# A change to a kernel

A Trainium2 kernel in Tile for eight cores. Each change is traced through the code before it is run; then its result is given, and at the end why.

## The inputs

From the reference program:

~~~python
kernel_name = 'mk_decoder_postln_d1_seqx_r4_1c490b'
~~~

The reference program's inputs, by name, type and shape, before any split over the cores:

~~~text
x: bfloat16 [16, 256, 512]
fside_S2_0: bfloat16 [256]
ctx_2048: bfloat16 [16, 256, 512]
L0_attn_w_norm: bfloat16 [512]
L0_attn_W_in: bfloat16 [2576, 512]
L0_attn_w_conv: bfloat16 [1024, 1, 4]
L0_attn_dt_bias: bfloat16 [16]
L0_attn_A_log: bfloat16 [16]
L0_attn_W_h2i: bfloat16 [1024, 16]
L0_attn_W_out: bfloat16 [512, 1024]
L0_xattn_k: bfloat16 [32, 512]
L0_ffn_W: bfloat16 [512, 512]
L0_ffn_b: bfloat16 [512]
L0_ffn_lora_A: bfloat16 [8, 16, 512]
L0_ffn_lora_B: bfloat16 [8, 512, 16]
L0_ffn_gate_w: bfloat16 [8, 512]
L0_ffn_gate_b: bfloat16 [8]
~~~

## The kernel

This version passes the check below.

~~~python
import numpy as np
import ml_dtypes
import concourse.tile as tile
import concourse.bass as bass
from concourse import mybir
BF = mybir.dt.bfloat16
F32 = mybir.dt.float32
U16 = mybir.dt.uint16
ALU = mybir.AluOpType
ACT = mybir.ActivationFunctionType
N_CORES = 8
def input_shard_spec():
    ax = ("core_a", "core_b", "hbm")
    return {"x": (ax, None, None), "ctx_2048": (ax, None, None)}
def _const_table():
    I = np.eye(128)
    J = I[::-1]
    bo = np.kron(np.eye(8), np.kron(np.ones((8, 8)), np.eye(2)))
    sel16 = np.zeros((128, 256))
    for h in range(16):
        sel16[h, h * 16:(h + 1) * 16] = 1.0
    selx = np.zeros((128, 8, 16))
    for c in range(8):
        selx[:64, c, 2 * c] = 1.0 / 64
        selx[64:, c, 2 * c + 1] = 1.0 / 64
    selT = np.zeros((128, 2, 16))
    for p in range(128):
        for t in range(2):
            selT[p, t, t * 8 + p // 16] = 1.0
    t = np.concatenate([I, selx.reshape(128, -1), selT.reshape(128, -1), J, bo, 2 * I, sel16, np.repeat(I, 2, axis=1)], axis=1)
    return t.astype(ml_dtypes.bfloat16)
def kernel(tc, ins, outs):
    nc = tc.nc
    out = outs[0]
    x_d, ctx_d = ins["x"], ins["ctx_2048"]
    tabn = _const_table()
    ncol = tabn.shape[1]
    tab_d = nc.inline_tensor(tabn, name="ctab")
    iota_d = nc.inline_tensor(np.tile(np.arange(8, dtype=np.float32), (128, 1)), name="iota8")
    kpad_d = nc.dram_tensor("kpad", [32, 640], BF)
    import contextlib
    es = contextlib.ExitStack()
    with es:
        wp = es.enter_context(tc.sbuf_pool(name="w", bufs=1))
        ps = es.enter_context(tc.psum_pool(name="ps", bufs=1))
        BUFS = dict(pj=3, cv=1, mm=1, acc=2, tr=1)
        TAG = dict(pbc="pj", pxi="pj", pz="pj", pdt="pj", pcv="cv", pyi="cv", pga="cv", pxt="mm", pxm="mm", pgr="mm", py="mm", pdr="mm", pgk="mm",
                   pY="pj", pr1="acc", po="acc", pf="pj")
        def psum(name, dt=F32, shape=(128, 512)):
            t = TAG.get(name, "tr")
            return ps.tile(list(shape), dt, name=name, tag=t, bufs=BUFS[t])
        krev = wp.tile([32, 640], BF, name="krev")
        nc.gpsimd.memset(krev[:], 0.0)
        grow = wp.tile([1, 136], BF, name="grow")
        nc.gpsimd.memset(grow[:], 0.0)
        warm = wp.tile([128, 512], BF, name="warm")
        nc.vector.memset(warm[:], 0.0)
        nc.scalar.preload_act_table_set("natural_log_exp_and_others")
        x_sb = wp.tile([128, 4, 512], BF, name="x_sb")
        def ldx(p):
            for b in range(2):
                nc.sync.dma_start(out=x_sb[b:128:2, 2 * p:2 * p + 2, :], in_=x_d[b, 128 * p:128 * p + 128, :].rearrange("(q t) d -> t q d", q=2))
        tab = wp.tile([128, ncol], BF, name="tab")
        wn = wp.tile([128, 512], BF, name="wn")
        WiT = wp.tile([128, 4, 2576], BF, name="WiT")
        Wi = ins["L0_attn_W_in"]
        def wi(a, n):
            nc.sync.dma_start_transpose(out=WiT[:, :, a:a + n], in_=Wi[a:a + n, :])
        ldx(0)
        ldx(1)
        nc.sync.dma_start(out=wn[:], in_=bass.AP(tensor=ins["L0_attn_w_norm"], offset=0, ap=[[0, 128], [1, 512]]))
        nc.sync.dma_start(out=tab[:, 0:288], in_=tab_d[:, 0:288])
        wi(2048, 528)
        dtb = wp.tile([16, 1], BF, name="dtb")
        nc.gpsimd.dma_start(out=dtb[:], in_=ins["L0_attn_dt_bias"][:].unsqueeze(1))
        alog = wp.tile([128, 2], BF, name="alog")
        for t in range(2):
            nc.gpsimd.dma_start(out=alog[:, t:t + 1], in_=bass.AP(tensor=ins["L0_attn_A_log"], offset=8 * t, ap=[[1, 8], [0, 16], [1, 1]]))
        wcv = wp.tile([128, 8, 4], BF, name="wcv")
        nc.gpsimd.dma_start(out=wcv[:], in_=ins["L0_attn_w_conv"].rearrange("(c p) o k -> p c (o k)", p=128))
        wi(1024, 256)
        wi(1280, 256)
        nc.sync.dma_start(out=tab[:, 288:ncol], in_=tab_d[:, 288:ncol])
        wi(1536, 256)
        wi(1792, 256)
        kraw = wp.tile([32, 512], BF, name="kraw")
        nc.sync.dma_start(out=kraw[:], in_=ins["L0_xattn_k"][:, :])
        wi(0, 512)
        wi(512, 512)
        wh = wp.tile([128, 8, 16], BF, name="wh")
        nc.sync.dma_start(out=wh[:], in_=ins["L0_attn_W_h2i"].rearrange("(c p) h -> p c h", p=128))
        ctx = wp.tile([128, 4, 512], BF, name="ctx")
        for b in range(2):
            nc.sync.dma_start(out=ctx[b:128:2], in_=ctx_d[b].rearrange("(q t) d -> t q d", q=4))
        WoT = wp.tile([128, 8, 512], BF, name="WoT")
        nc.sync.dma_start_transpose(out=WoT[:], in_=ins["L0_attn_W_out"][:, :])
        WfT = wp.tile([128, 4, 512], BF, name="WfT")
        GA = wp.tile([128, 4, 144], BF, name="GA")
        I = tab[:, 0:128]
        SELX = tab[:, 128:256].rearrange("p (c m) -> p c m", c=8)
        SELT = tab[:, 256:288].rearrange("p (c m) -> p c m", c=2)
        J = tab[:, 288:416]
        BO = tab[:, 416:544]
        I2 = tab[:, 544:672]
        SEL16 = tab[0:16, 672:928]
        IP = tab[:, 928:1184].rearrange("p (a b) -> p a b", b=2)
        nc.gpsimd.tensor_copy(out=krev[:, 0:512], in_=kraw[:, ::-1])
        nc.sync.dma_start(out=kpad_d[:, :], in_=krev[:])
        tp = es.enter_context(tc.sbuf_pool(name="tp", bufs=3))
        Tg = []
        for g in range(4):
            Tt = tp.tile([128, 8, 512], BF, name="T")
            Tg.append(Tt)
            nc.sync.dma_start(out=Tt[:],
                              in_=bass.AP(tensor=kpad_d, offset=g * 8 * 640, ap=[[1, 128], [640, 8], [1, 512]]))
            if g == 1:
                nc.sync.dma_start_transpose(out=WfT[:], in_=ins["L0_ffn_W"][:, :])
                nc.sync.dma_start_transpose(out=GA[:, :, 0:128], in_=ins["L0_ffn_lora_A"].rearrange("e r d -> (e r) d"))
                skip = wp.tile([128, 4], BF, name="skip")
                for q in range(4):
                    nc.sync.dma_start(out=skip[:, q:q + 1], in_=bass.AP(tensor=ins["fside_S2_0"], offset=64 * q, ap=[[1, 64], [0, 2], [1, 1]]))
                gw = wp.tile([8, 512], BF, name="gw")
                nc.sync.dma_start(out=gw[:], in_=ins["L0_ffn_gate_w"][:, :])
                brow = wp.tile([128, 512], BF, name="brow")
                nc.sync.dma_start(out=brow[:], in_=bass.AP(tensor=ins["L0_ffn_b"], offset=0, ap=[[0, 128], [1, 512]]))
                nc.sync.dma_start(out=grow[:, 128:136], in_=ins["L0_ffn_gate_b"][:].unsqueeze(0))
                lBn = wp.tile([128, 4, 8, 16], BF, name="lBn")
                for t in range(4):
                    nc.sync.dma_start(out=lBn[:, t], in_=ins["L0_ffn_lora_B"][:, t * 128:(t + 1) * 128, :].rearrange("e p r -> p e r"))
                iota = wp.tile([128, 8], F32, name="iota")
                nc.sync.dma_start(out=iota[:], in_=iota_d[:, :])
        ones = wp.tile([1, 128], BF, name="ones")
        nc.vector.memset(ones[:], 1.0)
        mhalf = wp.tile([128, 4], F32, name="mhalf")
        nc.gpsimd.memset(mhalf[:], -0.5)
        pwarm = psum("pwarm")
        for i in range(18):
            nc.tensor.matmul(pwarm[:], warm[:, 0:128], warm[:], start=True, stop=True)
        sp = es.enter_context(tc.sbuf_pool(name="s", bufs=2))
        xnT = wp.tile([128, 4, 2, 2, 128], BF, name="xnT")
        epsr = wp.tile([128, 1], F32, name="epsr")
        nc.vector.memset(epsr[:], 1.1920929e-07)
        def after(a, b):
            tc.add_manual_dep(a.ins, b.ins.name, mybir.DependencyInfo(mybir.DependencyClass.NoSync, mybir.DependencyReason.DATA), reason="order")
        last = {}
        def rms(p):
            ss = sp.tile([128, 2], F32, name="ss")
            pt = psum("ptx", BF, (128, 4, 2, 128))
            xws = []
            for l in range(2):
                junk = sp.tile([128, 512], BF, name="junk", tag="mine0", bufs=1)
                nc.scalar.activation(out=junk[:], in_=x_sb[:, 2 * p + l], func=ACT.Square, accum_out=ss[:, l:l + 1])
                xw = sp.tile([128, 512], BF, name="xw", tag="xx", bufs=4)
                nc.vector.tensor_tensor(out=xw[:], in0=x_sb[:, 2 * p + l], in1=wn[:], op=ALU.mult)
                xws.append(xw)
            lns = sp.tile([128, 2], F32, name="lns")
            nc.scalar.activation(out=lns[:], in_=ss[:], func=ACT.Ln, scale=1.0 / 512, bias=epsr[:])
            rst = sp.tile([128, 2], F32, name="rst")
            last["rms"] = nc.scalar.activation(out=rst[:], in_=lns[:], func=ACT.Exp, scale=-0.5)
            for l in range(2):
                xn = sp.tile([128, 512], BF, name="xn", tag="xx", bufs=4)
                nc.vector.tensor_scalar(out=xn[:], in0=xws[l][:], scalar1=rst[:, l:l + 1], scalar2=None, op0=ALU.mult)
                for kt in range(4):
                    nc.tensor.transpose(pt[:, kt, l], xn[:, kt * 128:(kt + 1) * 128], I)
            nc.vector.tensor_copy(out=xnT[:, :, p], in_=pt[:])
        wcv32 = wp.tile([128, 32], F32, name="wcv32")
        with tc.high_priority():
            rms(0)
        for i in range(4):
            nc.tensor.matmul(pwarm[:], warm[:, 0:128], warm[:], start=True, stop=True)
        rms(1)
        dtb32 = wp.tile([16, 1], F32, name="dtb32")
        nA = wp.tile([128, 2], F32, name="nA")
        dt16 = wp.tile([16, 512], BF, name="dt16")
        dA = wp.tile([128, 2, 2, 128, 2], F32, name="dA")
        def dt_all():
            nc.gpsimd.tensor_copy(out=dtb32[:], in_=dtb[:])
            after(nc.scalar.activation(out=nA[:], in_=alog[:], func=ACT.Exp), last["rms"])
            nc.gpsimd.tensor_scalar(out=nA[:], in0=nA[:], scalar1=-1.0, scalar2=None, op0=ALU.mult)
            pdt = psum("pdt", F32, (128, 512))
            for kt in range(4):
                nc.tensor.matmul(pdt[0:16, :], WiT[:, kt, 2048:2064], xnT[:, kt].rearrange("p a b t -> p (a b t)"), start=(kt == 0), stop=(kt == 3))
            dab = wp.tile([16, 512], F32, name="dab")
            nc.scalar.activation(out=dab[:], in_=pdt[0:16, :], func=ACT.Abs, bias=dtb32[:])
            nc.scalar.activation(out=dab[:], in_=dab[:], func=ACT.Exp, scale=-1.0)
            nc.scalar.activation(out=dab[:], in_=dab[:], func=ACT.Ln, bias=1.0)
            drl = wp.tile([16, 512], F32, name="drl")
            nc.vector.tensor_scalar(out=drl[:], in0=pdt[0:16, :], scalar1=dtb32[:], scalar2=0.0, op0=ALU.add, op1=ALU.max)
            nc.vector.tensor_tensor(out=dt16[:], in0=drl[:], in1=dab[:], op=ALU.add)
            for t in range(2):
                pd = psum("pdr")
                nc.tensor.matmul(pd[:], SEL16[:, t * 128:(t + 1) * 128], dt16[:], start=True, stop=True)
                last["dA"] = nc.scalar.activation(out=dA[:, t].rearrange("p a t b -> p (a t b)"), in_=pd[:], func=ACT.Exp, scale=nA[:, t:t + 1])
        dg = wp.tile([128, 128, 24], BF, name="dg")
        whT = wp.tile([16, 8, 128], BF, name="whT")
        def conv_setup():
            nc.gpsimd.tensor_copy(out=wcv32[:], in_=wcv[:].rearrange("p c k -> p (c k)"))
            wcp = wcv[:, 0:6].rearrange("p c k -> p (c k)").rearrange("p (a b) -> p a b", b=2)
            for h in range(2):
                qs = slice(64 * h, 64 * h + 64)
                nc.vector.tensor_tensor(out=dg[:, qs].rearrange("p m (a b) -> p m a b", b=2), in0=IP[:, qs].unsqueeze(2).broadcast_to([128, 64, 12, 2]),
                                        in1=wcp.unsqueeze(1).broadcast_to([128, 64, 12, 2]), op=ALU.mult)
            pw = psum("pw", BF, (128, 8, 128))
            for c in range(8):
                nc.tensor.transpose(pw[0:16, c], wh[:, c], I)
            nc.scalar.copy(out=whT[:], in_=pw[0:16])
        ctxT = wp.tile([128, 2, 4, 128, 2], BF, name="ctxT")
        ctxR = wp.tile([128, 2, 4, 128, 2], BF, name="ctxR")
        skip32 = wp.tile([128, 4], F32, name="skip32")
        nc.gpsimd.tensor_copy(out=skip32[:], in_=skip[:])
        BOs = wp.tile([128, 4, 128], BF, name="BOs")
        for q in range(4):
            nc.gpsimd.tensor_scalar(out=BOs[:, q], in0=BO, scalar1=skip32[:, q:q + 1], scalar2=None, op0=ALU.mult)
        def ctx_setup(p):
            pc = psum("pc", BF, (128, 4, 2, 128))
            for l in range(2):
                for kt in range(4):
                    nc.tensor.transpose(pc[:, kt, l], ctx[:, 2 * p + l, kt * 128:(kt + 1) * 128], I)
            nc.vector.tensor_copy(out=ctxT[:, p].rearrange("p k t b -> p (k t b)"), in_=pc[:].rearrange("p k l t -> p (k l t)"))
            for hf in range(2):
                pr = psum("pr")
                nc.tensor.matmul(pr[:], J, ctxT[:, p, 2 * hf:2 * hf + 2].rearrange("p k t b -> p (k t b)"), start=True, stop=True)
                nc.scalar.copy(out=ctxR[:, p, 2 * hf:2 * hf + 2].rearrange("p k t b -> p (k t b)"), in_=pr[:])
        lB = wp.tile([128, 512], BF, name="lB")
        def ffn_setup():
            pg = psum("pg", BF, (128, 4, 8))
            for kt in range(4):
                nc.tensor.transpose(pg[:, kt], gw[:, kt * 128:(kt + 1) * 128], tab[0:8, 0:8])
            nc.vector.tensor_copy(out=GA[:, :, 128:136], in_=pg[:])
            pl = psum("pl", BF, (128, 4, 128))
            for t in range(4):
                nc.tensor.transpose(pl[:, t], lBn[:, t].rearrange("p e r -> p (e r)"), I)
            nc.vector.tensor_copy(out=lB[:], in_=pl[:].rearrange("p a b -> p (a b)"))
        xiS = wp.tile([128, 8, 518], BF, name="xiS")
        nc.gpsimd.memset(xiS[:, :, 0:6], 0.0)
        hst = [wp.tile([128, 2, 128, 2], F32, name=f"hst{p}") for p in range(2)]
        kvp = es.enter_context(tc.sbuf_pool(name="kvp", bufs=1))
        st = es.enter_context(tc.sbuf_pool(name="st", bufs=4))
        def layernorm(pb, dst, split=False):
            s6 = st.tile([128, 6], F32, name="s6")
            nc.vector.bn_stats(out=s6[:], in_=pb[:])
            mv = st.tile([128, 2], F32, name="mv")
            nc.vector.bn_aggr(out=mv[:], in_=s6[:])
            rs = st.tile([128, 1], F32, name="rs")
            nc.vector.tensor_scalar(out=rs[:], in0=mv[:, 1:2], scalar1=1e-5, scalar2=None, op0=ALU.add)
            rs2 = st.tile([128, 1], F32, name="rs2")
            nc.gpsimd.tensor_tensor(out=rs2[:], in0=rs[:], in1=mhalf[:, 0:1], op=ALU.pow)
            if split:
                nc.vector.tensor_scalar(out=dst[:, 0:256], in0=pb[:, 0:256], scalar1=mv[:, 0:1], scalar2=rs2[:], op0=ALU.subtract, op1=ALU.mult)
            nm = st.tile([128, 1], F32, name="nm")
            (nc.gpsimd if split else nc.vector).tensor_scalar(out=nm[:], in0=mv[:, 0:1], scalar1=rs2[:], scalar2=-1.0, op0=ALU.mult, op1=ALU.mult)
            h = 256 if split else 0
            nc.scalar.activation(out=dst[:, h:], in_=pb[:, h:], func=ACT.Identity, scale=rs2[:], bias=nm[:])
        def mamba(p):
            xn = xnT[:, :, p].rearrange("p k l t -> p k (l t)")
            BC = []
            for which in range(2):
                pb = psum("pbc", F32, (128, 2, 256))
                for t in range(2):
                    c0 = 2064 + which * 256 + t * 128
                    for kt in range(4):
                        nc.tensor.matmul(pb[:, t], WiT[:, kt, c0:c0 + 128], xn[:, kt], start=(kt == 0), stop=(kt == 3))
                sb = sp.tile([128, 2, 256], BF, name=f"bc{which}")
                nc.scalar.copy(out=sb[:], in_=pb[:])
                BC.append(sb)
            if p == 0:
                dt_all()
                conv_setup()
            pxm = psum("pxm")
            xsl = []
            o0 = 256 * p
            for c2 in range(4):
                pb = psum("pxi", F32, (128, 2, 256))
                for j in range(2):
                    c0 = 1024 + (c2 + 4 * j) * 128
                    for kt in range(4):
                        nc.tensor.matmul(pb[:, j], WiT[:, kt, c0:c0 + 128], xn[:, kt], start=(kt == 0), stop=(kt == 3))
                nc.scalar.copy(out=xiS[:, c2::4, 6 + o0:262 + o0], in_=pb[:])
                xs = sp.tile([128, 2, 256], BF, name="xs", bufs=4)
                xsl.append(xs)
                npe = 2 if c2 < 2 else 1
                pv = psum("pcv", F32, (128, 2, 256))
                for j in range(npe):
                    for k in range(4):
                        nc.tensor.matmul(pv[:, j], dg[:, :, (c2 + 4 * j) * 4 + k], xiS[:, c2 + 4 * j, o0 + 2 * k:o0 + 2 * k + 256], start=(k == 0), stop=(k == 3))
                silus = [nc.scalar.activation(out=xs[:, 0:npe], in_=pv[:, 0:npe], func=ACT.Silu)]
                if npe == 1:
                    c = c2 + 4
                    ca = sp.tile([128, 256], F32, name="ca")
                    nc.vector.tensor_scalar(out=ca[:], in0=xiS[:, c, o0:o0 + 256], scalar1=wcv32[:, c * 4:c * 4 + 1], scalar2=None, op0=ALU.mult)
                    for k in range(1, 4):
                        nc.vector.scalar_tensor_tensor(out=ca[:], in0=xiS[:, c, o0 + 2 * k:o0 + 2 * k + 256], scalar=wcv32[:, c * 4 + k:c * 4 + k + 1],
                                                       in1=ca[:], op0=ALU.mult, op1=ALU.add)
                    silus.append(nc.scalar.activation(out=xs[:, 1], in_=ca[:], func=ACT.Silu))
                if p == 0:
                    for a in silus:
                        after(a, last["dA"])
            for c in range(8):
                nc.tensor.matmul(pxm[0:16, 0:256], SELX[:, c], xsl[c % 4][:, c // 4], start=(c == 0), stop=(c == 7))
            g16 = sp.tile([16, 256], BF, name="g16")
            nc.vector.tensor_tensor(out=g16[:], in0=pxm[0:16, 0:256], in1=dt16[:, 256 * p:256 * p + 256], op=ALU.mult)
            pgr = psum("pgr", F32, (128, 2, 256))
            for t in range(2):
                nc.tensor.matmul(pgr[:, t], SEL16[:, t * 128:(t + 1) * 128], g16[:], start=True, stop=True)
            u = sp.tile([128, 2, 256], F32, name="u", bufs=1)
            nc.vector.tensor_tensor(out=u[:], in0=pgr[:], in1=BC[0][:], op=ALU.mult)
            for t in range(2):
                for b in range(2):
                    init = 0.0 if p == 0 else hst[0][:, t, 127, b:b + 1]
                    nc.vector.tensor_tensor_scan(out=hst[p][:, t, :, b], data0=dA[:, t, p, :, b], data1=u[:, t].rearrange("p (t b) -> p t b", b=2)[:, :, b],
                                                 initial=init, op0=ALU.mult, op1=ALU.add)
            hc = sp.tile([128, 2, 256], BF, name="hc")
            nc.vector.tensor_tensor(out=hc[:], in0=hst[p][:].rearrange("p a t b -> p a (t b)"), in1=BC[1][:], op=ALU.mult)
            py = psum("py")
            for t in range(2):
                nc.tensor.matmul(py[0:16, 0:256], SELT[:, t], hc[:, t], start=(t == 0), stop=(t == 1))
            y16 = sp.tile([16, 256], BF, name="y16")
            nc.scalar.copy(out=y16[:], in_=py[0:16, 0:256])
            zs = sp.tile([128, 8, 256], BF, name="zs")
            yz = zs
            for c2 in range(4):
                pb = psum("pz", F32, (128, 2, 256))
                for j in range(2):
                    c0 = (c2 * 2 + j) * 128
                    for kt in range(4):
                        nc.tensor.matmul(pb[:, j], WiT[:, kt, c0:c0 + 128], xn[:, kt], start=(kt == 0), stop=(kt == 3))
                a = nc.scalar.activation(out=zs[:, 2 * c2:2 * c2 + 2], in_=pb[:], func=ACT.Silu)
                if p == 0:
                    after(a, last["dA"])
            for c2 in range(4):
                pyi = psum("pyi", F32, (128, 2, 256))
                for j in range(2):
                    nc.tensor.matmul(pyi[:, j], whT[:, c2 * 2 + j], y16[:], start=True, stop=True)
                nc.vector.tensor_tensor(out=yz[:, 2 * c2:2 * c2 + 2], in0=pyi[:], in1=zs[:, 2 * c2:2 * c2 + 2], op=ALU.mult)
            vs = []
            for l in range(2):
                pr = psum("pr1")
                nc.tensor.matmul(pr[:], I2, x_sb[:, 2 * p + l], start=True, stop=False)
                for c in range(8):
                    nc.tensor.matmul(pr[:], yz[:, c, l * 128:(l + 1) * 128], WoT[:, c], start=False, stop=(c == 7))
                v = sp.tile([128, 512], BF, name=f"v{l}")
                layernorm(pr, v[:])
                vs.append(v)
            return vs
        def prep(q, v):
            p, l = q // 2, q % 2
            pt = psum("pvt", BF, (128, 4, 128))
            for kt in range(4):
                nc.tensor.transpose(pt[:, kt], v[:, kt * 128:(kt + 1) * 128], I)
            vT = sp.tile([128, 4, 64, 2], BF, name="vT")
            nc.scalar.copy(out=vT[:].rearrange("p k t b -> p (k t b)"), in_=pt[:].rearrange("p k t -> p (k t)"))
            return vT
        def mkkv(q, vT):
            p, l = q // 2, q % 2
            kv = kvp.tile([128, 4, 8, 128], BF, name="kv", bufs=2)
            for mb in range(4):
                i0 = vT[:, mb].rearrange("p (h i) b -> p h i b", i=8).unsqueeze(3).broadcast_to([128, 8, 8, 8, 2])
                i1 = ctxT[:, p, mb, 64 * l:64 * l + 64].rearrange("p (h j) b -> p h j b", j=8).unsqueeze(2).broadcast_to([128, 8, 8, 8, 2])
                nc.vector.tensor_tensor(out=kv[:, mb].rearrange("p h (i j b) -> p h i j b", i=8, j=8), in0=i0, in1=i1, op=ALU.mult)
            return kv
        def skip_term(q, v):
            w = sp.tile([128, 512], BF, name="wsk", tag="xx", bufs=4)
            nc.gpsimd.tensor_tensor(out=w[:], in0=v[:], in1=ctx[:, q], op=ALU.mult)
            pg = psum("pgk")
            nc.tensor.matmul(pg[:], BOs[:, q], w[:], start=True, stop=True)
            s = sp.tile([128, 512], BF, name="sk")
            nc.vector.tensor_tensor(out=s[:], in0=pg[:], in1=ctx[:, q], op=ALU.mult)
            nc.gpsimd.tensor_tensor(out=s[:], in0=s[:], in1=v[:], op=ALU.add)
            return s
        def conv(q, kv, hg, P):
            p, l = q // 2, q % 2
            Y = sp.tile([128, 4, 4, 128], BF, name="Y")
            for h4 in range(4):
                h = hg * 4 + h4
                py = psum("pY", F32, (128, 4, 128))
                for d in range(4):
                    nc.tensor.matmul(py[:, d:4], Tg[q][:, h, 384 - 128 * d:512 - 128 * d], kv[:, 0:4 - d, h], start=(d == 0), stop=(d == 3))
                nc.scalar.copy(out=Y[:, :, h4], in_=py[:])
            for lb in range(4):
                t0 = 64 * l + 32 * hg
                in1 = ctxR[:, p, lb, t0:t0 + 32].rearrange("p (h i) b -> p h i b", i=8).unsqueeze(3).broadcast_to([128, 4, 8, 8, 2])
                nc.vector.tensor_tensor(
                    out=P[:, lb, :, 64 * hg:64 * hg + 64].rearrange("p i (h j b) -> p h i j b", h=4, b=2),
                    in0=Y[:, lb].rearrange("p h (i j b) -> p h i j b", i=8, j=8), in1=in1, op=ALU.mult)
        def isum(q, sv, P):
            for lp in range(2):
                ls = slice(2 * lp, 2 * lp + 2)
                for n in (4, 2):
                    (nc.gpsimd if n == 4 and q < 3 else nc.vector).tensor_tensor(out=P[:, ls, 0:n], in0=P[:, ls, 0:n], in1=P[:, ls, n:2 * n], op=ALU.add)
            po = psum("po")
            for lb in range(4):
                for i in range(2):
                    nc.tensor.matmul(po[:, lb * 128:(lb + 1) * 128], P[:, lb, i], J, start=(lb == 0 and i == 0), stop=False)
            nc.tensor.matmul(po[:], I, sv[:], start=False, stop=True)
            o = sp.tile([128, 512], BF, name="x3", tag="xx", bufs=4)
            layernorm(po, o[:], split=(q == 3))
            return o
        def ffn1(q, x3):
            pt = psum("pt3", BF, (128, 4, 128))
            for kt in range(4):
                nc.tensor.transpose(pt[:, kt], x3[:, kt * 128:(kt + 1) * 128], I)
            x3T = sp.tile([128, 4, 128], BF, name="x3T")
            nc.scalar.copy(out=x3T[:], in_=pt[:])
            pga = psum("pga")
            for kt in range(4):
                nc.tensor.matmul(pga[:, 0:136], x3T[:, kt], GA[:, kt, 0:136], start=(kt == 0), stop=False)
            nc.tensor.matmul(pga[:, 0:136], ones[:], grow[:], start=False, stop=True)
            pf = psum("pf")
            x3b = sp.tile([128, 512], BF, name="x3b")
            nc.gpsimd.tensor_tensor(out=x3b[:], in0=x3[:], in1=brow[:], op=ALU.add)
            for kt in range(4):
                nc.tensor.matmul(pf[:], x3T[:, kt], WfT[:, kt], start=(kt == 0), stop=False)
            nc.tensor.matmul(pf[:], I, x3b[:], start=False, stop=False)
            return pga, pf
        def ffn2(q, pga, pf):
            lg = st.tile([128, 8], F32, name="lg")
            nc.vector.tensor_copy(out=lg[:], in_=pga[:, 128:136])
            mx = st.tile([128, 8], F32, name="mx")
            nc.vector.max(out=mx[:], in_=lg[:])
            ix = st.tile([128, 8], U16, name="ix")
            nc.vector.max_index(out=ix[:], in_max=mx[:], in_values=lg[:])
            ixf = st.tile([128, 2], F32, name="ixf")
            nc.vector.tensor_copy(out=ixf[:], in_=ix[:, 0:2])
            df = st.tile([128, 1], F32, name="df")
            nc.vector.tensor_tensor(out=df[:], in0=mx[:, 0:1], in1=mx[:, 1:2], op=ALU.subtract)
            th = st.tile([128, 1], F32, name="th")
            nc.scalar.activation(out=th[:], in_=df[:], func=ACT.Tanh, scale=0.5)
            ga = st.tile([128, 8], F32, name="ga")
            nc.vector.tensor_scalar(out=ga[:], in0=iota[:], scalar1=ixf[:, 0:1], scalar2=0.5, op0=ALU.is_equal, op1=ALU.mult)
            gb = st.tile([128, 8], F32, name="gb")
            nc.vector.tensor_scalar(out=gb[:], in0=iota[:], scalar1=ixf[:, 1:2], scalar2=0.5, op0=ALU.is_equal, op1=ALU.mult)
            gp = st.tile([128, 8], F32, name="gp")
            nc.vector.tensor_tensor(out=gp[:], in0=ga[:], in1=gb[:], op=ALU.add)
            gd = st.tile([128, 8], F32, name="gd")
            nc.vector.tensor_tensor(out=gd[:], in0=ga[:], in1=gb[:], op=ALU.subtract)
            gs = st.tile([128, 8], F32, name="gs")
            nc.vector.scalar_tensor_tensor(out=gs[:], in0=gd[:], scalar=th[:], in1=gp[:], op0=ALU.mult, op1=ALU.add)
            xa = sp.tile([128, 8, 16], BF, name="xa")
            nc.vector.tensor_tensor(out=xa[:], in0=pga[:, 0:128].rearrange("p (e r) -> p e r", e=8), in1=gs[:].unsqueeze(2).broadcast_to([128, 8, 16]), op=ALU.mult)
            pxt = psum("pxt", BF, (128, 128))
            nc.tensor.transpose(pxt[:], xa[:].rearrange("p e r -> p (e r)"), I)
            xaT = sp.tile([128, 128], BF, name="xaT")
            nc.scalar.copy(out=xaT[:], in_=pxt[:])
            nc.tensor.matmul(pf[:], xaT[:], lB[:], start=False, stop=True)
            mine = sp.tile([128, 512], BF, name="mine", tag=f"mine{q % 2}", bufs=1)
            layernorm(pf, mine[:], split=(q == 3))
            with tc.high_priority():
                inc = cc.remote_dma_broadcast_einops(outg[q], mine[:], remote_sem=cc.sems[q], repeat="R p f -> S p R f")
            cc.wait_inc(cc.sems[q], inc, acquire=[outg[q]])
            for b in range(2):
                nc.sync.dma_start(out=out.rearrange("(r b) (q t) d -> b q t r d", b=2, t=64)[b, q], in_=outg[q][b:128:2])
        def newP():
            return kvp.tile([128, 4, 8, 128], BF, name="P", bufs=2)
        v0 = mamba(0)
        ctx_setup(0)
        vT0 = prep(0, v0[0])
        vT1 = prep(1, v0[1])
        v1 = mamba(1)
        kv0 = mkkv(0, vT0)
        kv1 = mkkv(1, vT1)
        ctx_setup(1)
        P0, P1 = newP(), newP()
        conv(0, kv0, 0, P0)
        conv(0, kv0, 1, P0)
        sv0 = skip_term(0, v0[0])
        sv1 = skip_term(1, v0[1])
        conv(1, kv1, 0, P1)
        vT2 = prep(2, v1[0])
        vT3 = prep(3, v1[1])
        kv2 = mkkv(2, vT2)
        conv(1, kv1, 1, P1)
        x30 = isum(0, sv0, P0)
        kv3 = mkkv(3, vT3)
        P2, P3 = newP(), newP()
        conv(2, kv2, 0, P2)
        conv(2, kv2, 1, P2)
        x31 = isum(1, sv1, P1)
        sv2 = skip_term(2, v1[0])
        sv3 = skip_term(3, v1[1])
        conv(3, kv3, 0, P3)
        ffn_setup()
        conv(3, kv3, 1, P3)
        x32 = isum(2, sv2, P2)
        x33 = isum(3, sv3, P3)
        og0 = wp.tile([128, 4, 2576], BF, name="og0", tag="WiT")
        og0v = og0[:].rearrange("p a b -> p (a b)")[:, 0:8192].rearrange("p (t r f) -> p t r f", t=2, r=8)
        og1 = wp.tile([128, 8, 518], BF, name="og1", tag="xiS")
        og2 = wp.tile([128, 8, 512], BF, name="og2", tag="WoT")
        outg = [og0v[:, 0], og0v[:, 1], og1[:].rearrange("p a b -> p (a b)")[:, 0:4096].rearrange("p (r f) -> p r f", r=8), og2[:]]
        with tc.collective(replica_groups=[list(range(8))], shared_outs=outg, sems=4) as cc:
            f0 = ffn1(0, x30)
            f1 = ffn1(1, x31)
            ffn2(0, *f0)
            f2 = ffn1(2, x32)
            ffn2(1, *f1)
            f3 = ffn1(3, x33)
            ffn2(2, *f2)
            ffn2(3, *f3)
~~~

## The check

Each version is built for the chip and then run in the instruction-level simulator with its race detector on. The run must end, and the outputs must be finite and agree with the reference within bounds. A version can fail by a data race, a semaphore race, a deadlock, NaN or inf, wrong values, a read of memory that it has not written, or a refusal by the build. The simulator fills memory that was never written with NaN and refuses most reads of bytes that still belong to an earlier tile. Tile gives a tile its slot at its first write; tiles of one tag take their slots in the order in which the code first writes them, while other ready work may be reordered; a deadlock over slots is found when the kernel is built.

## Change 1, to the kernel above

~~~diff
--- before.py
+++ after.py
@@ -3,12 +3,22 @@
 import concourse.tile as tile
 import concourse.bass as bass
 from concourse import mybir
+from concourse.libnrt import TRN2_NUM_CORES_PER_NODE, PhysicalAddress, get_dma_mask_from_physical, logical_to_physical_core_id
 BF = mybir.dt.bfloat16
 F32 = mybir.dt.float32
 U16 = mybir.dt.uint16
 ALU = mybir.AluOpType
 ACT = mybir.ActivationFunctionType
 N_CORES = 8
+def _gather_plan(node_id_4):
+    phys = [logical_to_physical_core_id(lg, node_id_4, trn_type="TRN2") for lg in range(TRN2_NUM_CORES_PER_NODE)]
+    plan = {}
+    for lg, ps in enumerate(phys):
+        first = lg - lg % N_CORES
+        pd = phys[first]
+        total = sum(get_dma_mask_from_physical(phys[first + r], pd).bit_count() for r in range(N_CORES))
+        plan[ps] = (lg % N_CORES, pd, get_dma_mask_from_physical(ps, pd), total)
+    return plan
 def input_shard_spec():
     ax = ("core_a", "core_b", "hbm")
     return {"x": (ax, None, None), "ctx_2048": (ax, None, None)}
@@ -412,6 +422,17 @@
                 nc.tensor.matmul(pf[:], x3T[:, kt], WfT[:, kt], start=(kt == 0), stop=False)
             nc.tensor.matmul(pf[:], I, x3b[:], start=False, stop=False)
             return pga, pf
+        plans = [_gather_plan(0), _gather_plan(1)]
+        n_arms = TRN2_NUM_CORES_PER_NODE * (1 if plans[0] == plans[1] else 4)
+        def send(q, mine, cc):
+            for arm in tc.SwitchCoreId([mybir.EngineType.Pool], n=n_arms):
+                rank, pd, mask, total = plans[arm.node_id_4 & 1][arm.pa.phys]
+                to = PhysicalAddress.from_phys(pd)
+                cc.remote_dma_fused([bass.RemoteDMATransfer(
+                    dma_engine_mask=mask, srcs=[mine[:]], dsts=[bass.Dst(outg[q][:, rank], rid=to.rid, pnc=to.pnc, write_sem=cc.sems[q].sem)],
+                    alu_op=bass.HOSTGEN_ALU_COPY)])
+                if rank == 0:
+                    cc.wait_inc(cc.sems[q], total, acquire=[outg[q]])
         def ffn2(q, pga, pf):
             lg = st.tile([128, 8], F32, name="lg")
             nc.vector.tensor_copy(out=lg[:], in_=pga[:, 128:136])
@@ -445,10 +466,11 @@
             mine = sp.tile([128, 512], BF, name="mine", tag=f"mine{q % 2}", bufs=1)
             layernorm(pf, mine[:], split=(q == 3))
             with tc.high_priority():
-                inc = cc.remote_dma_broadcast_einops(outg[q], mine[:], remote_sem=cc.sems[q], repeat="R p f -> S p R f")
-            cc.wait_inc(cc.sems[q], inc, acquire=[outg[q]])
-            for b in range(2):
-                nc.sync.dma_start(out=out.rearrange("(r b) (q t) d -> b q t r d", b=2, t=64)[b, q], in_=outg[q][b:128:2])
+                send(q, mine, cc)
+            for arm in tc.SwitchCoreId([mybir.EngineType.SP], n=n_arms):
+                if arm.logical % N_CORES == 0:
+                    for b in range(2):
+                        nc.sync.dma_start(out=out.rearrange("(r b) (q t) d -> b q t r d", b=2, t=64)[b, q], in_=outg[q][b:128:2])
         def newP():
             return kvp.tile([128, 4, 8, 128], BF, name="P", bufs=2)
         v0 = mamba(0)
~~~

### Trace

1. Hunks in order.
 - A libnrt import, and `_gather_plan(node_id_4)`, which maps a physical core to (rank, leader's physical id, DMA engine mask, total).
 - Inside `kernel`, `plans`, `n_arms` and `send(q, mine, cc)`. `send` is a per-core switch on Pool. It issues one `remote_dma_fused` from `mine` to `outg[q][:, rank]` with `cc.sems[q]`, and for rank 0 a `cc.wait_inc`.
 - In `ffn2`, the broadcast, its wait and the unconditional output DMAs go. `send` and a switch on SP around the same two output DMAs replace them.
 - No PSUM bank, pool tag, tile shape or `bufs` changes.

2. `_gather_plan` by hand. For lg = 0, `first` = 0, `pd = phys[0]`, and the entry has rank 0. For lg = 5, `first` = 0, rank 5, same `pd`. For lg = 7, rank 7. For lg = 8, `first` = 8, rank 0 of the next group. `total` sums the bit counts of the eight sender masks toward the group's own leader. Every member of a group therefore carries the same total, and it counts exactly the masks that its members use. The dictionary is keyed by physical id and looked up with `arm.pa.phys`, so the same numbering serves both sides.

3. Does the increment count match the wait? Each sender uses `dma_engine_mask=mask`, with mask = `get_dma_mask_from_physical(ps, pd)`. The Trainium skill's DMA page says each participating engine's last descriptor is a strongly ordered +1 on the semaphore, landing after that engine's data. With m_r bits set for rank r, the leader receives the sum of m_r if each masked engine posts one. That is `total`, and it includes rank 0's own transfer to itself, since r runs from 0 to 7. A sum waited for in full cannot pass early, because no other transfer increments `cc.sems[q]`. Whether the builder really posts one per mask bit on this call is not printed. The formula has no other evident meaning, and nothing on the page contradicts it.

4. Is each q separate? `sems=4`, and q = 0, 1, 2, 3 use sems 0 to 3 once each, so no later transfer can fill an earlier count. A semaphore on a non-leader receives nothing, because every destination names `to.rid` and `to.pnc` of the leader. It also has no wait there, because the wait sits under `if rank == 0`. No wait is left without increments.

5. Destination shape. `outg[0]` is `og0v[:, 0]`, shape [128, 8, 512], so `outg[0][:, 5]` is [128, 512], equal to `mine[:]`. `outg[1]` is `og0v[:, 1]`. `outg[2]` is 4096 elements per partition of og1 (8 × 518 = 4144 available), viewed as 8 × 512. `outg[3]` is [128, 8, 512]. Ranks 0 to 7 fill all eight r slots, so the leader's read `outg[q][b:128:2]` for b = 0, 1 covers only received bytes. The broadcast's `"R p f -> S p R f"` put source rank R at index R of the third position, which is the same layout.

6. Who writes before the SP read? On the leader, `cc.wait_inc(cc.sems[q], total, acquire=[outg[q]])` marks the tile as acquired inside the Pool switch. The SP switch comes later in program order and reads `outg[q]`. Tile tracks that read after the acquire and generates the cross-engine wait. A switch is scheduled as a unit, so the SP block waits for the Pool block. On a non-leader the Pool arm contains no `cc.wait_inc`, and the SP arm issues no DMA, so nothing there reads an unfilled `outg`.

7. Could a remote write reach the leader while `WiT`, `xiS` or `WoT` is still in use? og0 shares tag `WiT`, og1 `xiS` and og2 `WoT`. The protection is `tc.collective(..., shared_outs=outg, sems=4)`, whose line is unchanged and whose readiness exchange covers the shared outputs. `remote_dma_fused` is called on that `cc` as the broadcast was. Whether the fused form takes the readiness wait as the broadcast did is not printed. The destinations are slices of declared shared outputs, so no printed line shows an uncovered access.

8. Reuse of `mine`. Tag `mine{q % 2}` has bufs=1: q = 0 and 2 use `mine0`, q = 1 and 3 use `mine1`. At q = 2, `layernorm` overwrites the bytes that the q = 0 transfer reads. On the leader the wait for q = 0 also covers its own send. On rank 5 no such wait exists, so the source's release must come from the transfer's local completion. `srcs=[mine[:]]` is an operand that Tile records as a read, and Tile generates the semaphores for such a write after read. `junk` also uses tag `mine0`, but its writes end in `rms`, long before.

9. Deadlock. The leader's Pool now blocks in the switch at high priority until seven peers have sent q. Each peer's send of q needs its own Pool, ACT, DVE and PE work, and no peer waits for data from the leader. The leader's own send precedes its wait in the arm. While blocked at q = 0, the leader's Pool delays its `x3b` and `pow` work for later q, but peers need none of that for their q = 0 send. If the scheduler lifts the q = 1 switch ahead of other Pool work, it still depends on `mine` of q = 1. No cycle forms, even across cores.

10. Neighbours on Pool. After the q = 0 switch come `x3b` work, the `pow` operations for later layernorms and, for q = 3, the `nm` operation. They read tiles written by other engines or in fp32 [128, 1] shapes, and Tile orders them. Operands are legal: both ends of the transfer are SBUF, bf16 to bf16, with no cast or accumulate.

11. Arms. If both plans agree, the switch has one arm per core of a node; otherwise four times that. `plans[arm.node_id_4 & 1]` picks between the two by parity. The SP switch chooses by `arm.logical % N_CORES == 0`, while Pool's rank comes from lg, also modulo 8. Leaders agree between the two, provided `arm.logical` is the lg numbering. Arms with no SP instruction are empty bodies.

12. What becomes of `out` on the seven other cores? Before, all eight wrote the full result. Now only rank 0 does. The printed check says outputs must be finite and agree with the reference. It does not say whether the output of every core is compared or only the first's. If all were compared, seven copies would remain unwritten and show NaN. The gather covers the full `out` on the leader: r 0..7, b 0..1, q 0..3, t 0..63.

13. Weighing. Counts, shapes, semaphores and ordering close from printed lines. The riskiest new access is the leader's SP read of `outg[q]`, closed by `cc.wait_inc(..., total, acquire=[outg[q]])`. The remaining exposure is step 12's unwritten copies, which would appear as NaN, followed by the fused call's readiness handling. The forecast is a pass, with those two doubts.

Verdict before the run: it passes the check (chance of passing: 64 in 100).

### Result

The version passed the check.

## Why change 1 passed

A near version read memory that it had not written, or went out of bounds:

~~~text
concourse.bass_interp.WorkerFailure: Worker process crashed during simulation: 2 (exit code 1), 3 (exit code 1), 4 (exit code 1), 6 (exit code 1), 7 (exit code 1), 8 (exit code 1)
Worker 2 raised RuntimeError: Attempt to read data for sbuf tensor og0_1260 (id: 172) accessed memory that's potentially conflicting with
- WiT_110 (line 75, id: 12)
(The other workers' errors are in this exception's `raised`, and on stderr.)
~~~

From that version to this one:

~~~diff
--- before.py
+++ after.py
@@ -468,6 +468,8 @@
             with tc.high_priority():
                 send(q, mine, cc)
-            for b in range(2):
-                nc.sync.dma_start(out=out.rearrange("(r b) (q t) d -> b q t r d", b=2, t=64)[b, q], in_=outg[q][b:128:2])
+            for arm in tc.SwitchCoreId([mybir.EngineType.SP], n=n_arms):
+                if arm.logical % N_CORES == 0:
+                    for b in range(2):
+                        nc.sync.dma_start(out=out.rearrange("(r b) (q t) d -> b q t r d", b=2, t=64)[b, q], in_=outg[q][b:128:2])
         def newP():
             return kvp.tile([128, 4, 8, 128], BF, name="P", bufs=2)
~~~

The easiest place to break is `outg[q]` on a core that is no leader. In `send`, every `dsts` names the leader through `rid=to.rid, pnc=to.pnc`, so only the leader's `outg` receives bytes. On the other cores og0 shares the tag of `WiT` and nothing writes it there.

The near version kept `nc.sync.dma_start(..., in_=outg[q][b:128:2])` on every core. Six workers crashed; the printed error, worker 2's, says that the read of og0 conflicts with `WiT`. The rule, from the check and the message, is that most reads of bytes still belonging to an earlier tile are refused, and this DMA's read is one of them. The line that prevents it is `if arm.logical % N_CORES == 0:`, under which only a leader issues the two reads.

On the leader, the order comes from `cc.wait_inc(cc.sems[q], total, acquire=[outg[q]])`. It announces a count and holds no engine; this core's later reads of `outg[q]` wait. The SP reads stand after the Pool switch's join, so they wait for the largest `total` over the arms, and the join pads the other arms up to it. All eight ranks push into `outg[q][:, rank]`, so the eight slices are filled before the read. Each q has its own semaphore.

On a chip. No chip run of this version is shown, and a pass in the simulator leaves that open.

The trace in hindsight. The forecast was right. Step 6 decided it: "on a non-leader ... the SP arm issues no DMA, so nothing there reads an unfilled `outg`".

Step 9 is false where it says "The leader's Pool now blocks in the switch": here `cc.wait_inc`, without `block_collective=True`, executes nothing and holds no engine; later accesses to `outg[q]` wait. For the same reason step 6's "so the SP block waits for the Pool block" is not what orders the leader's read: that read waits for the announced count on `cc.sems[q]`. Step 4 is false where it says that a non-leader "has no wait there": every announced count is waited for at the end of the kernel, and the join's padding meets it on the arms that announced nothing.

Step 8's "On the leader the wait for q = 0 also covers its own send" is false as protection of `mine`: the acquire list holds only `outg[q]`.

Steps 3 and 7 rested on unseen builder behaviour, one increment per mask bit and readiness in the fused call; the pass shows no fault from either in this run. Step 12's doubt is settled for this check: writing from rank 0 alone was accepted.

To carry over. When a broadcast to all cores becomes a gather to one leader, check that every read of the gathered buffer is confined to the cores that receive the bytes, and that the leader's read follows the announced count.
